# A change to a kernel

A Trainium2 kernel in raw Bass. Each change is traced through the code before it is run; then its result is given, and at the end why.

## The inputs

From the reference program:

~~~python
kernel_name = 'mk_decoder_postln_d1_seqx_r8_0bf160'
~~~

The reference program's inputs, by name, type and shape:

~~~text
x: float32 [8, 128, 512]
ctx_4096: float32 [8, 128, 512]
mask_1x1xSxS2_ff0: float32 [1, 1, 128, 128]
L0_xattn_q_proj_w: float32 [4096, 512]
L0_xattn_k_proj_w: float32 [1024, 512]
L0_xattn_v_proj_w: float32 [1024, 512]
L0_xattn_o_proj_w: float32 [512, 4096]
L0_xattn_q_norm_w: float32 [128]
L0_xattn_k_norm_w: float32 [128]
L0_ffn_gate_w: float32 [513, 3]
L0_ffn_gate_b: float32 [3]
L0_ffn_w1: float32 [3, 512, 512]
L0_ffn_b1: float32 [3, 512]
L0_ffn_w2: float32 [3, 512, 512]
L0_ffn_b2: float32 [3, 512]
~~~

## The kernel

This version passes the check below. Parts that the changes do not touch are left out, as marked.

~~~python
from contextlib import ExitStack
import concourse.bass as bass
from concourse import mybir
F32 = mybir.dt.float32
F32R = mybir.dt.float32r
ACT = mybir.ActivationFunctionType
ALU = mybir.AluOpType
AX = mybir.AxisListType.X
P = 128
B = 8
D = 512
KT = D // P
T = B * P
HALF_T = T // 2
G = 8
R = 4
CH = 8
CG = 4
GL = 16
CL = CG * GL
E = 3
VIS = int(P * 0.3)
EPS = 1e-5
NT = G * B
RING = 6
NR = 32
NB = P // NR
SELF_SCALE = float(P) ** -0.5
HEAD_SCALE = float(P) ** -0.5
class Chain:
    def __init__(self, eng, sem):
        self.eng, self.sem, self.base, self.n = eng, sem, 0, 0
    def __call__(self, ins):
        self.n += 1
        ins.then_inc(self.sem, 1)
        self.eng.wait_ge(self.sem, self.base + self.n)
class Semaphores:
    def __init__(self, sem):
# ... lines 39 to 78 left out
        self.q_squared = sem("q_squared")
# ... lines 80 to 83 left out
        self.s_max = sem("s_max")
        self.s_exp = sem("s_exp")
        self.s_rsum = sem("s_rsum")
        self.p_done = sem("p_done")
        self.p_turned = sem("p_turned")
        self.p_hi_done = sem("p_hi_done")
        self.p_lo_done = sem("p_lo_done")
        self.v_hi_done = sem("v_hi_done")
        self.v_lo_done = sem("v_lo_done")
        self.pv_done = sem("pv_done")
        self.at_hi_done = sem("at_hi_done")
        self.at_lo_done = sem("at_lo_done")
# ... lines 96 to 99 left out
        self.row_sums = sem("row_sums")
# ... lines 101 to 124 left out
        self.x_dma = [sem(f"x_dma{i}") for i in range(2)]
        self.q_out_dma = [sem(f"q_out_dma{i}") for i in range(2)]
        self.q_in_dma = [sem(f"q_in_dma{i}") for i in range(2)]
def after(eng, sem, value):
    if not isinstance(value, int) or value > 0:
        eng.wait_ge(sem, value)
def build(nc, x_nat, x_cols, x_rows, ctx_t, mask, wq_t, wkv_t, wo_t, qn_w, kn_w,
          gate_wt, gate_last, gate_bias, w1, b1_t, w2, b2, out, q_dram):
    with ExitStack() as stack:
        cur = [(nc.sbuf_base + 63) // 64 * 64]
        at = {}
        def sb(name, shape, dt=F32):
            size = 4
            for n in shape[1:]:
                size *= n
            at[name] = cur[0]
            t = nc.alloc_sbuf_tensor_at(name, shape, dt, offset=cur[0])
            cur[0] += (size + 31) // 32 * 32
            assert cur[0] <= nc.sbuf_usable_end, (name, cur[0])
            return t
        def bank(name):
            return stack.enter_context(nc.psum_tensor(name, [P, 512], F32))
        ident = sb("ident", [P, P])
# ... lines 148 to 170 left out
        rsum = sb("rsum", [P, R])
# ... lines 172 to 215 left out
        wo_hi_b = sb("wo_hi_b", [P, 2, D], F32R)
        wo_lo_b = sb("wo_lo_b", [P, 2, D], F32R)
        sx = sb("sx", [P, R, P])
        pr = sb("pr", [P, R, P])
        pt_hi = sb("pt_hi", [P, R, P], F32R)
        pt_lo = sb("pt_lo", [P, R, P], F32R)
        at_hi = sb("at_hi", [P, R, P], F32R)
        at_lo = sb("at_lo", [P, R, P], F32R)
        assert cur[0] <= at_k_only
        cur[0] = at_k_only
        v_hi = sb("v_hi", [P, B, P], F32R)
        v_lo = sb("v_lo", [P, B, P], F32R)
# ... lines 228 to 231 left out
        def wq_slot(m):
            n = m % RING
            if n < 4:
                return wq_hi_a[:, n, :], wq_lo_a[:, n, :]
            return wq_hi_b[:, n - 4, :], wq_lo_b[:, n - 4, :]
        def wo_slot(m):
            n = m % RING
            if n < 4:
                return wo_hi_a[:, n, :], wo_lo_a[:, n, :]
            return wo_hi_b[:, n - 4, :], wo_lo_b[:, n - 4, :]
        w1_hi, w1_lo, w2_hi, w2_lo = [None] * E, [None] * E, [None] * E, [None] * E
        def place(where, e, hi, lo, name):
            cur[0] = where
            hi[e] = sb(f"{name}_hi{e}", [P, KT, D], F32R)
            lo[e] = sb(f"{name}_lo{e}", [P, KT, D], F32R)
            return cur[0]
# ... lines 248 to 271 left out
        pb = [bank(f"bank{i}") for i in range(8)]
        K_BANKS = ((3, 4), (6, 7))
        X_BANKS = (0, 1, 2, 5)
        X2_BANKS = (7, 7, 2, 7, 2, 7, 2, 6)
        Q_BANKS = (2, 3)
        PV_BANK = 6
        Y_BANKS = (3, 4, 5, 7)
        s = Semaphores(lambda name: stack.enter_context(nc.semaphore(name)))
        N_CONST_DMA = 6
        block = stack.enter_context(nc.Block())
        FF = [(w, e, k) for e in range(E) for w in (0, 1) for k in range(KT)]
        ff_index = {wek: n for n, wek in enumerate(FF)}
        LAST = G * B - 1
        @block.sync
        def _(sp):
            def load_kv(n):
                raw_w = (wk_raw, wv_raw)[n // 8]
                sp.dma_start(raw_w[:, n % 4, bass.ts(n // 4 % 2, 512)], wkv_t[n]).then_inc(s.kv_dma[n], 16)
            def load_ctx(i):
                sp.dma_start(ctx_raw[:, i, 1, :], ctx_t[i]).then_inc(s.ctx_dma[i], 16)
            def load_cols(i):
                after(sp, s.a_scores, i - 1)
                sp.dma_start(cols[:, i % 2, :], x_cols[i]).then_inc(s.cols_dma[i % 2], 16)
            def load_rows(i):
                after(sp, s.a_msg, i - 1)
                sp.dma_start(rows[:, i % 2, :], x_rows[i]).then_inc(s.rows_dma[i % 2], 16)
            def load_x(half):
                c = slice(256 * half, 256 * half + 256)
                sp.dma_start(x1[:, :, c], x_nat[:, :, c].rearrange("b c l -> c b l")).then_inc(s.x_dma[half], 16)
# ... lines 301 to 323 left out
            for i in range(2, CH):
# ... lines 325 to 329 left out
                if i < 6:
                    load_kv(4 + 2 * i)
                    load_kv(5 + 2 * i)
            def load_wq(m):
                after(sp, s.wq_lo_done, m - 1)
                sp.dma_start(raw[:, m % 2, :], wq_t[m]).then_inc(s.wq_dma[m % 2], 16)
            def load_wo(m):
                after(sp, s.wo_lo_done, m - 1)
                sp.dma_start(raw[:, 2 + m % 2, :], wo_t[m]).then_inc(s.wo_dma[m % 2], 16)
            def turn_blocks(t):
                n = t % 2
                sp.wait_ge(s.q_blocked, t + 1)
                after(sp, s.q_in_dma[n], 16 * NB * (t // 2))
                sp.dma_start(q_dram[n], q_b[:, n, :]).then_inc(s.q_out_dma[n], 16)
                sp.wait_ge(s.q_out_dma[n], 16 * (t // 2 + 1))
                after(sp, s.s_done, t - 1)
                blocks = q_dram[n].rearrange("(i c) (j f) -> j c i f", i=NB, j=NB)
                for j in range(NB):
                    sp.dma_start(q_t[NR * j:NR * j + NR, n].rearrange("p (i r) h -> p i (r h)", i=NB),
                                 blocks[j]).then_inc(s.q_in_dma[n], 16)
            def load_ff(first, end):
                for n in range(first, end):
                    w, e, k = FF[n]
                    after(sp, s.ff_lo_done, n - 3)
                    sp.dma_start(raw[:, n % 4, :], (w1, w2)[w][e, k * P:(k + 1) * P, :]).then_inc(s.ff_dma[n % 4], 16)
            load_wq(0)
            load_wq(1)
            load_wo(0)
            load_wo(1)
            for m in range(2, 6):
                load_wq(m)
            turn_blocks(0)
            load_wo(2)
            turn_blocks(1)
            load_wo(3)
            for i in range(NT):
                g, j = i // B, i % B
                last = g == G - 1
                if i + 2 < NT:
                    turn_blocks(i + 2)
                if j == 0 and g:
                    load_wo(4 * g + 3)
                if j == 1 and not last:
                    load_wq(4 * g + 6)
                if j == 2 and not last:
                    load_wo(4 * g + 4)
                if j == 3 and not last:
                    load_wq(4 * g + 7)
                if j == 4 and not last:
                    load_wo(4 * g + 5)
                if j == 5 and not last:
                    load_wo(4 * g + 6)
                if j == 6 and g < G - 2:
                    load_wq(4 * g + 8)
                if j == 7 and g < G - 2:
                    load_wq(4 * g + 9)
                if last and j == 2:
                    sp.wait_ge(s.wq_lo_done, 4 * G)
                    sp.wait_ge(s.wo_lo_done, 4 * G)
                    load_ff(0, 4)
            sp.wait_ge(s.s_done, NT)
            for e in range(E):
                sp.dma_start(gate_b[:, e, :], gate_wt[e:e + 1, :].to_broadcast([P, D])).then_inc(s.gate_dma, 16)
            load_ff(4, 24)
            sp.wait_ge(s.at_lo_done, LAST + 1)
            sp.wait_ge(s.o_done, LAST + 1)
            for e in range(E):
                sp.dma_start(b2_b[:, e, :], b2[e:e + 1, :].to_broadcast([P, D])).then_inc(s.b2_dma, 16)
            for b in range(B):
                sp.wait_ge(s.ln_out, 2 * B + b + 1)
# ... lines 400 to 402 left out
        def _(pool):
            link = Chain(pool, s.pool_link)
            def keep(t, compare, base, pattern, per_partition):
                link(pool.affine_select(out=t, in_=t, compare_op=compare, fill=0.0, base=base,
                                        pattern=pattern, channel_multiplier=per_partition))
# ... lines 408 to 416 left out
            def rsqrt(dst, src, n):
                return pool.tensor_tensor(dst, src, neghalf[:, 0:n], ALU.pow)
            def split(hi, lo, raw, hi_done, lo_done, n):
                shape = list(raw.shape)
                unit = ones[:] if len(shape) == 2 else ones[:].unsqueeze(1)
                pool.tensor_tensor(hi, raw, unit.to_broadcast(shape), ALU.mult).then_inc(hi_done, 1)
                pool.wait_ge(hi_done, n + 1)
                pool.tensor_tensor(lo, raw, hi, ALU.subtract).then_inc(lo_done, 1)
            def split_ctx(i):
                pool.wait_ge(s.ctx_dma[i], 16)
                split(ctx_hl[:, i, 0, :], ctx_hl[:, i, 1, :], ctx_raw[:, i, 1, :], s.ctx_hi_done, s.ctx_lo_done, i)
# ... lines 428 to 436 left out
            def keys_rsqrt(i):
                pool.wait_ge(s.k_mean, i + 1)
                rsqrt(k_rstd[:], k_ms[:], G).then_inc(s.k_rsqrt, 1)
# ... lines 440 to 463 left out
            def ln_rsqrt_half(half):
                pool.wait_ge(s.ln_var, half + 1)
                b = slice(4 * half, 4 * half + 4)
                rsqrt(rstd[:, b], ve[:, b], 4).then_inc(s.ln_rstd, 1)
# ... lines 468 to 474 left out
            def split_v(g, half):
                b = slice(4 * half, 4 * half + 4)
                if g:
                    pool.wait_ge(s.pv_done, B * (g - 1) + 4 * half + 4)
                split(v_hi[:, b, :], v_lo[:, b, :], v_all[:, b, bass.ts(g, P)], s.v_hi_done, s.v_lo_done, 2 * g + half)
            def queries_rsqrt(t):
                pool.wait_ge(s.q_mean, t + 1)
                after(pool, s.s_masked, t - 1)
                rsqrt(q_rstd[:, t % 2, :], q_ms[:, t % 2, :], R).then_inc(s.q_rsqrt, 1)
# ... lines 484 to 491 left out
            def ln_rsqrt(n, b):
                pool.wait_ge(s.ln_var, n)
                rsqrt(rstd[:, b:b + 1], ve[:, b:b + 1], 1).then_inc(s.ln_rstd, 1)
            def split_ff(first, end):
                for n in range(first, end):
                    w, e, k = FF[n]
                    hi, lo = ((w1_hi, w1_lo), (w2_hi, w2_lo))[w]
                    pool.wait_ge(s.ff_dma[n % 4], 16 * (n // 4 + 1))
                    split(hi[e][:, k, :], lo[e][:, k, :], raw[:, n % 4, :], s.ff_hi_done, s.ff_lo_done, n)
# ... lines 501 to 542 left out
        def _(act):
            def copy(dst, src):
                return act.activation(dst, src, ACT.Copy)
            def split_kv(first, end):
                for n in range(first, end):
                    act.wait_ge(s.kv_dma[n], 16)
                    hi, raw_w = ((wk_hi, wk_raw), (wv_hi, wv_raw))[n // 8]
                    cols_ = bass.ts(n // 4 % 2, 512)
                    copy(hi[:, n % 4, cols_], raw_w[:, n % 4, cols_]).then_inc(s.kv_hi_done, 1)
            def self_exp(i):
                act.wait_ge(s.a_sub, i + 1)
                act.activation(sc_exp[:], sc_sub[:], ACT.Exp, scale=SELF_SCALE).then_inc(s.a_exp, 1)
            def save_probs(i):
                act.wait_ge(s.a_turned, i + 1)
                after(act, s.a_msg, i)
                copy(block_pt[:], pb[1][:]).then_inc(s.a_probs_t, 1)
            def square_keys(n, i, half):
                act.wait_ge(s.k_projected, n + 1)
                after(act, s.k_mean, i - 1)
                after(act, s.k_squared, n)
                for c in range(4):
                    ins = act.activation(junk[:, bass.ts(c, P)], pb[K_BANKS[i % 2][half]][:, bass.ts(c, P)], ACT.Square,
                                         accum_out=k_ss[:, i % 2, 4 * half + c:4 * half + c + 1])
                ins.then_inc(s.k_squared, 1)
            def save_keys(i, half):
                act.wait_ge(s.k_turned, 2 * i + half + 1)
                if i == 0 and half == 0:
                    act.wait_ge(s.wqk_done, 1)
                act.activation(k_t[:, 4 * half:4 * half + 4, bass.ts(i, P)], pb[5][:].rearrange("p (g t) -> p g t", g=4),
                               ACT.Copy, scale=wqk[:, 0:1]).then_inc(s.k_saved, 1)
            def save_values(i):
                act.wait_ge(s.v_done, 2 * i + 2)
                for half in range(2):
                    copy(v_all[:, i, bass.ts(half, 512)], pb[K_BANKS[i % 2][half]][:]).then_inc(s.v_saved, 1)
            def save_hi(n, b, hi, bank_):
                act.wait_ge(s.x_turned, B * n + b + 1)
                copy(hi[:, :, bass.ts(b, P)], pb[bank_][:].rearrange("p (k t) -> p k t", k=KT)).then_inc(s.x_hi_done, 1)
            split_kv(0, 4)
            self_exp(0)
# ... lines 582 to 618 left out
            def square_q(t):
                act.wait_ge(s.q_blocked, t + 1)
                after(act, s.q_mean, t - 1)
                after(act, s.q_squared, t)
                if t == 0:
                    act.wait_ge(s.k_squared, 2 * B)
                if t == LAST:
                    act.wait_ge(s.row_sums, 1)
                heads = lambda a: a.rearrange("p (j h c) -> p h j c", j=NB, h=R)
                for h in range(R):
                    ins = act.activation(heads(junk[:])[:, h], heads(pb[Q_BANKS[t % 2]][:])[:, h], ACT.Square,
                                         accum_out=q_ss[:, t % 2, h:h + 1])
                ins.then_inc(s.q_squared, 1)
            def exps(t):
                act.wait_ge(s.s_max, t + 1)
                for h in range(R):
                    ins = act.activation(sx[:, h, :], sx[:, h, :], ACT.Exp, bias=neg_max[:, h:h + 1],
                                         accum_out=esum[:, h:h + 1])
                ins.then_inc(s.s_exp, 1)
            def save_p(t):
                act.wait_ge(s.p_turned, t + 1)
                after(act, s.pv_done, t)
                copy(pt_hi[:], pb[1][:]).then_inc(s.p_hi_done, 1)
            def save_attention(t):
                act.wait_ge(s.pv_done, t + 1)
                after(act, s.o_done, t)
                copy(at_hi[:], pb[PV_BANK][:]).then_inc(s.at_hi_done, 1)
            def row_sum(b):
                act.wait_ge(s.ln_out, B + b + 1)
                act.wait_ge(s.q_squared, LAST if b == 0 else NT)
                after(act, s.row_sums, b)
                act.activation(junk[:], x1[:, b, :], ACT.Abs, accum_out=row_abs[:, b:b + 1]).then_inc(s.row_sums, 1)
            def save_x2(b):
                save_hi(1, b, x2_hi, X2_BANKS[b])
            square_q(0)
            save_values(B - 1)
            square_q(1)
            for i in range(NT):
                if i >= 2:
                    save_attention(i - 2)
                exps(i)
                if i >= 1:
                    save_p(i - 1)
                if i + 2 < NT:
                    square_q(i + 2)
                if i >= NT - 4:
                    if i == NT - 4:
                        act.wait_ge(s.v_lo_done, 2 * G)
                    save_x2(i - NT + 4)
                    row_sum(i - NT + 4)
            save_attention(LAST - 1)
            save_p(LAST)
            save_x2(4)
            row_sum(4)
            def activate(unit, m):
                e = unit % E
                n = KT * unit + m
                act.wait_ge(s.pre_done, n + 1)
                after(act, s.hid_lo_done, n - 1)
                func = (ACT.Tanh, ACT.Gelu, ACT.Silu)[e]
                act.activation(hid[:, m % 2, :], pb[m % 2][:], func, bias=b1_sb[:, e, m:m + 1]).then_inc(s.act_done, 1)
                act.wait_ge(s.act_done, n + 1)
                after(act, s.y_done, 4 * unit)
                copy(hid_hi[:, m, :], hid[:, m % 2, :]).then_inc(s.hid_hi_done, 1)
            activate(0, 0)
            save_attention(LAST)
            for m in range(1, KT):
                save_x2(4 + m)
                row_sum(4 + m)
                activate(0, m)
            for t in range(4):
                act.wait_ge(s.y_done, t + 1)
                copy(y_raw[:, t, :], pb[Y_BANKS[t]][:]).then_inc(s.y_saved, 1)
            for m in range(KT):
                activate(1, m)
# ... lines 694 to 699 left out
        def _(dve):
            link = Chain(dve, s.dve_link)
            def rest(lo, raw, hi):
                return dve.tensor_tensor(lo, raw, hi, ALU.subtract)
            def split_kv(first, end):
                for n in range(first, end):
                    dve.wait_ge(s.kv_hi_done, n + 1)
                    hi, lo, raw_w = ((wk_hi, wk_lo, wk_raw), (wv_hi, wv_lo, wv_raw))[n // 8]
                    cols_ = bass.ts(n // 4 % 2, 512)
                    rest(lo[:, n % 4, cols_], raw_w[:, n % 4, cols_], hi[:, n % 4, cols_]).then_inc(s.kv_lo_done, 1)
            def key_means(i):
                dve.wait_ge(s.k_squared, 3 if i == 0 else 2 * i + 2)
                after(dve, s.k_rsqrt, i)
                dve.tensor_scalar(k_ms[:], k_ss[:, i % 2, :], 1.0 / P, EPS, ALU.mult, ALU.add).then_inc(s.k_mean, 1)
            def norm_keys(i):
                dve.wait_ge(s.k_rsqrt, i + 1)
                after(dve, s.k_turned, 2 * i)
                for half in range(2):
                    g = slice(4 * half, 4 * half + 4)
                    ins = dve.tensor_tensor(k_raw[:, g, :], pb[K_BANKS[i % 2][half]][:].rearrange("p (g d) -> p g d", g=4),
                                            k_rstd[:, g].unsqueeze(2).to_broadcast([P, 4, P]), ALU.mult)
                ins.then_inc(s.k_normed, 1)
# ... lines 722 to 741 left out
            def add_messages(i):
                dve.wait_ge(s.a_msg, i + 1)
                if i % 4 == 0:
                    dve.wait_ge(s.x_dma[i // 4], 16)
                xs = x1[:, :, bass.ts(i, CL)]
                dve.scalar_tensor_tensor(out=xs, in0=xs, scalar=2.0, in1=pb[2][:].rearrange("p (l n) -> p n l", n=B),
                                         op0=ALU.mult, op1=ALU.add).then_inc(s.a_added, 1)
# ... lines 749 to 779 left out
            def ln_first(half):
                for b in range(4 * half, 4 * half + 4):
                    ins = dve.bn_aggr(mv[:, b, :], bn[:, b, :])
                link(ins)
                b = slice(4 * half, 4 * half + 4)
                dve.tensor_scalar(ve[:, b], mv[:, b, 1], EPS, None, ALU.add).then_inc(s.ln_var, 1)
# ... lines 786 to 791 left out
            def ln_stats(b):
                link(dve.bn_stats(bn[:, b, :], x1[:, b, :]))
                link(dve.bn_aggr(mv[:, b, :], bn[:, b, :]))
                dve.tensor_scalar(ve[:, b:b + 1], mv[:, b, 1:2], EPS, None, ALU.add).then_inc(s.ln_var, 1)
            def ln_apply(n, b):
                dve.wait_ge(s.ln_rstd, n)
                dve.tensor_scalar(x1[:, b, :], x1[:, b, :], mv[:, b, 0:1], rstd[:, b:b + 1],
                                  ALU.subtract, ALU.mult).then_inc(s.ln_out, 1)
            def save_lo(n, b, hi, lo, bank_):
                dve.wait_ge(s.x_hi_done, B * n + b + 1)
                cols_ = bass.ts(b, P)
                rest(lo[:, :, cols_], pb[bank_][:].rearrange("p (k t) -> p k t", k=KT), hi[:, :, cols_]).then_inc(s.x_lo_done, 1)
            norm_keys(B - 1)
            for b in range(4):
# ... lines 806 to 816 left out
            def mean_q(t):
                dve.wait_ge(s.q_squared, t + 1)
                after(dve, s.q_rsqrt, t - 1)
                dve.tensor_scalar(q_ms[:, t % 2, :], q_ss[:, t % 2, :], 1.0 / P, EPS, ALU.mult, ALU.add).then_inc(s.q_mean, 1)
            def block_q(t):
                dve.wait_ge(s.q_done, t + 1)
                after(dve, s.q_out_dma[t % 2], 16 * (t // 2))
                dve.transpose(out=q_b[:, t % 2, :].rearrange("p (j r h) -> p j h r", j=NB, h=R),
                              in_=pb[Q_BANKS[t % 2]][:].rearrange("p (j h c) -> p j h c", j=NB, h=R)).then_inc(s.q_blocked, 1)
            block_q(0)
            mean_q(0)
            block_q(1)
            def scores(t):
                dve.wait_ge(s.s_done, t + 1)
                after(dve, s.p_done, t)
                dve.wait_ge(s.q_rsqrt, t + 1)
                for h in range(R):
                    ins = dve.scalar_tensor_tensor(out=sx[:, h, :], in0=pb[0][:, bass.ts(h, P)],
                                                   scalar=q_rstd[:, t % 2, h:h + 1], in1=mask_sb[:],
                                                   op0=ALU.mult, op1=ALU.add)
                ins.then_inc(s.s_masked, 1)
                dve.wait_ge(s.s_masked, t + 1)
                dve.tensor_reduce(neg_max[:], sx[:], AX, ALU.max, negate=True).then_inc(s.s_max, 1)
            def normalise(t):
                dve.wait_ge(s.s_exp, t + 1)
                dve.reciprocal(rsum[:], esum[:]).then_inc(s.s_rsum, 1)
                dve.wait_ge(s.s_rsum, t + 1)
                after(dve, s.p_turned, t)
                dve.tensor_tensor(pr[:], sx[:], rsum[:].unsqueeze(2).to_broadcast([P, R, P]), ALU.mult).then_inc(s.p_done, 1)
            def p_rest(t):
                dve.wait_ge(s.p_hi_done, t + 1)
                rest(pt_lo[:], pb[1][:].rearrange("p (h t) -> p h t", h=R), pt_hi[:]).then_inc(s.p_lo_done, 1)
            def add_o(t):
                b = t % B
                dve.wait_ge(s.o_done, t + 1)
                dve.tensor_tensor(x1[:, b, :], x1[:, b, :], pb[4][:], ALU.add).then_inc(s.o_added, 1)
            def attention_rest(t):
                dve.wait_ge(s.at_hi_done, t + 1)
                rest(at_lo[:], pb[PV_BANK][:].rearrange("p (h t) -> p h t", h=R), at_hi[:]).then_inc(s.at_lo_done, 1)
            def x2_rest(b):
                save_lo(1, b, x2_hi, x2_lo, X2_BANKS[b])
            def stats_when_added(b):
                dve.wait_ge(s.o_added, LAST - B + b + 2)
                ln_stats(b)
            for i in range(NT):
                b = i - NT + 6
                if i + 1 < NT:
                    mean_q(i + 1)
                if i >= 2:
                    attention_rest(i - 2)
                scores(i)
                if b >= 1:
                    ln_apply(2 + b, b - 1)
                if i + 2 < NT:
                    block_q(i + 2)
                normalise(i)
                if i >= 1:
                    p_rest(i - 1)
                if i >= NT - 4:
                    x2_rest(i - NT + 4)
                if i >= 2:
                    add_o(i - 2)
                if b >= 0:
                    stats_when_added(b)
            attention_rest(LAST - 1)
            p_rest(LAST)
            ln_apply(8, 5)
            x2_rest(4)
            add_o(LAST - 1)
            stats_when_added(B - 2)
            attention_rest(LAST)
            def hid_rest(unit, m):
                dve.wait_ge(s.hid_hi_done, KT * unit + m + 1)
                rest(hid_lo[:, m, :], hid[:, m % 2, :], hid_hi[:, m, :]).then_inc(s.hid_lo_done, 1)
            hid_rest(0, 0)
            ln_apply(9, 6)
            x2_rest(5)
            add_o(LAST)
            stats_when_added(B - 1)
            hid_rest(0, 1)
            x2_rest(6)
            ln_apply(10, 7)
            hid_rest(0, 2)
            x2_rest(7)
            hid_rest(0, 3)
            dve.wait_ge(s.gate_dma, 16 * E)
            dve.wait_ge(s.ln_out, 2 * B)
            dve.wait_ge(s.row_sums, B)
            dve.wait_ge(s.o_done, LAST + 1)
            for i in range(E * B):
                e, b = i // B, i % B
# ... lines 908 to 960 left out
            def weigh(unit, t, src):
                b, e = 4 * (unit // E) + t, unit % E
                return dve.scalar_tensor_tensor(out=x1[:, b, :], in0=src, scalar=coef[:, e, b:b + 1],
                                                in1=x1[:, b, :], op0=ALU.mult, op1=ALU.add)
            def add_y(unit, t):
                if unit:
                    dve.wait_ge(s.y_done, 4 * unit + t + 1)
                else:
                    dve.wait_ge(s.y_saved, t + 1)
                weigh(unit, t, pb[Y_BANKS[t]][:] if unit else y_raw[:, t, :]).then_inc(s.y_added, 1)
# ... lines 971 to 992 left out
        def _(pe):
            def three(out_ap, pairs):
                n = 3 * len(pairs)
                i = 0
                for w_hi, w_lo, m_hi, m_lo in pairs:
                    for w, m in ((w_hi, m_hi), (w_hi, m_lo), (w_lo, m_hi)):
                        ins = pe.matmul(out_ap, w, m, start=(i == 0), stop=(i == n - 1))
                        i += 1
                return ins
# ... lines 1002 to 1010 left out
            def keys(i, half):
                pe.wait_ge(s.ctx_lo_done, i + 1)
                after(pe, s.k_normed, i - 1)
                project(wk_hi, wk_lo, i, half, K_BANKS[i % 2][half], 1 + 4 * half if i == 0 else 0).then_inc(s.k_projected, 1)
            def values(i, half):
                if i < 2:
                    pe.wait_ge(s.k_normed, 7 + i)
                else:
                    pe.wait_ge(s.v_saved, 2 * i - 3 + half)
                project(wv_hi, wv_lo, i, half, K_BANKS[i % 2][half], 9 + 4 * half if i == 0 else 0).then_inc(s.v_done, 1)
            def turn_keys(i, half):
                pe.wait_ge(s.k_normed, i + 1)
                after(pe, s.k_saved, 2 * i + half)
                for c in range(4):
                    ins = pe.transpose(pb[5][:, bass.ts(c, P)], k_raw[:, 4 * half + c, :], ident[:])
                ins.then_inc(s.k_turned, 1)
            def self_scores(i):
                pe.wait_ge(s.cols_dma[i % 2], 16 * (i // 2) + 16)
                after(pe, s.a_extracted, i)
                for c in range(CG):
                    w = cols[:, i % 2, bass.ts(c, P)]
                    ins = pe.matmul(pb[0][:, bass.ts(c, P)], w, w, start=True, stop=True)
                ins.then_inc(s.a_scores, 1)
            def turn_probs(i):
                pe.wait_ge(s.a_probs, i + 1)
                after(pe, s.a_probs_t, i)
                for c in range(CG):
                    ins = pe.transpose(pb[1][:, bass.ts(c, P)], block_p[:, c, :], ident[:])
                ins.then_inc(s.a_turned, 1)
            def messages(i):
                pe.wait_ge(s.a_probs_t, i + 1)
                pe.wait_ge(s.rows_dma[i % 2], 16 * (i // 2) + 16)
                after(pe, s.a_added, i)
                for c in range(CG):
                    ins = pe.matmul(pb[2][:, bass.ts(c, P)], rows[:, i % 2, bass.ts(c, P)], block_pt[:, c, :],
                                    start=True, stop=True)
                ins.then_inc(s.a_msg, 1)
            def turn_x(b):
                pe.wait_ge(s.ln_out, b + 1)
                if b == 3:
                    pe.wait_ge(s.k_saved, 2 * B)
                after(pe, s.x_lo_done, b - 3)
                for k in range(KT):
                    ins = pe.transpose(pb[X_BANKS[b % 4]][:, bass.ts(k, P)], x1[:, b, bass.ts(k, P)], ident[:])
                ins.then_inc(s.x_turned, 1)
# ... lines 1056 to 1085 left out
            for i in range(3, 7):
# ... lines 1087 to 1089 left out
                values(i, 1)
            def turn_x2(b):
                pe.wait_ge(s.ln_out, B + b + 1)
                if b == 1:
                    pe.wait_ge(s.x_lo_done, B + 1)
                elif b == 2:
                    pe.wait_ge(s.q_squared, NT - 1)
                elif b > 2:
                    pe.wait_ge(s.x_lo_done, B + b - 1)
                for k in range(KT):
                    ins = pe.transpose(pb[X2_BANKS[b]][:, bass.ts(k, P)], x1[:, b, bass.ts(k, P)], ident[:])
                ins.then_inc(s.x_turned, 1)
            def queries(t):
                g, b = t // B, t % B
                if t == 0:
                    pe.wait_ge(s.x_lo_done, B)
                if t == 1:
                    pe.wait_ge(s.v_saved, 2 * B - 2)
                after(pe, s.q_squared, t - 1)
                tok = bass.ts(b, P)
                for k in range(KT):
                    if b == 0:
                        pe.wait_ge(s.wq_lo_done, KT * g + k + 1)
                    hi, lo = wq_slot(KT * g + k)
                    bank_ = pb[Q_BANKS[t % 2]][:]
                    pe.matmul(bank_, x_hi[:, k, tok], hi, start=(k == 0), stop=False)
                    pe.matmul(bank_, x_hi[:, k, tok], lo, start=False, stop=False)
                    ins = pe.matmul(bank_, x_lo[:, k, tok], hi, start=False, stop=(k == KT - 1))
                    if b == B - 1 and k < KT - 1:
                        ins.then_inc(s.wq_used, 1)
                ins.then_inc(s.q_done, 1)
            def scores(t):
                g, b = t // B, t % B
                pe.wait_ge(s.q_in_dma[t % 2], 16 * NB * (t // 2 + 1))
                after(pe, s.s_masked, t)
                for h in range(R):
                    ins = pe.matmul(pb[0][:, bass.ts(h, P)], q_t[:, t % 2, :, h], k_t[:, g, bass.ts(b, P)],
                                    start=True, stop=True)
                ins.then_inc(s.s_done, 1)
            def turn_p(t):
                pe.wait_ge(s.p_done, t + 1)
                after(pe, s.p_lo_done, t)
                for h in range(R):
                    ins = pe.transpose(pb[1][:, bass.ts(h, P)], pr[:, h, :], ident[:])
                ins.then_inc(s.p_turned, 1)
            def attend(t):
                g, b = t // B, t % B
                pe.wait_ge(s.p_lo_done, t + 1)
                pe.wait_ge(s.v_lo_done, 2 * g + 1 + b // 4)
                if t:
                    pe.wait_ge(s.at_lo_done, t)
                else:
                    pe.wait_ge(s.v_saved, 2 * B)
                flat = lambda a: a[:].rearrange("p h t -> p (h t)")
                three(pb[PV_BANK][:], [(v_hi[:, b, :], v_lo[:, b, :], flat(pt_hi), flat(pt_lo))]).then_inc(s.pv_done, 1)
            def project_out(t):
                g, b = t // B, t % B
                pe.wait_ge(s.at_lo_done, t + 1)
                after(pe, s.o_added, t)
                for h in range(R):
                    if b == 0:
                        pe.wait_ge(s.wo_lo_done, R * g + h + 1)
                    hi, lo = wo_slot(R * g + h)
                    pe.matmul(pb[4][:], at_hi[:, h, :], hi, start=(h == 0), stop=False)
                    pe.matmul(pb[4][:], at_hi[:, h, :], lo, start=False, stop=False)
                    ins = pe.matmul(pb[4][:], at_lo[:, h, :], hi, start=False, stop=(h == R - 1))
                    if b == B - 1 and h < R - 1:
                        ins.then_inc(s.wo_used, 1)
                ins.then_inc(s.o_done, 1)
            queries(0)
            values(B - 1, 0)
            values(B - 1, 1)
            queries(1)
            pe.wait_ge(s.consts, 2)
            for i in range(NT):
                scores(i)
                if i + 2 < NT:
                    queries(i + 2)
                if i >= NT - 4:
                    turn_x2(i - NT + 4)
                if i >= 1:
                    turn_p(i - 1)
                if i >= 2:
                    project_out(i - 2)
                if i >= 1:
                    attend(i - 1)
            def before_activation(unit, m):
                half, e = unit // E, unit % E
                n = KT * unit + m
                pe.wait_ge(s.ff_lo_done, ff_index[0, e, KT - 1] + 1)
                pe.wait_ge(s.x_lo_done, B + 4 + 4 * half)
                after(pe, s.act_done, n - 1)
                cols_ = bass.ts(half, HALF_T)
                three(pb[m % 2][:], [(w1_hi[e][:, k, bass.ts(m, P)], w1_lo[e][:, k, bass.ts(m, P)],
                                      x2_hi[:, k, cols_], x2_lo[:, k, cols_]) for k in range(KT)]).then_inc(s.pre_done, 1)
            def output(e, m, t, finish):
                for i, (w, r) in enumerate(((hid_hi, w2_hi), (hid_hi, w2_lo), (hid_lo, w2_hi))):
                    ins = pe.matmul(pb[Y_BANKS[t]][:], w[:, m, bass.ts(t, P)], r[e][:, m, :],
                                    start=(m == 0 and i == 0), stop=(finish and i == 2))
                if finish:
                    ins.then_inc(s.y_done, 1)
            turn_p(LAST)
            turn_x2(4)
            before_activation(0, 0)
            attend(LAST)
            project_out(LAST - 1)
            project_out(LAST)
            turn_x2(5)
            before_activation(0, 1)
            turn_x2(6)
            before_activation(0, 2)
            turn_x2(7)
            before_activation(0, 3)
            pe.wait_ge(s.o_added, NT)
            for unit in range(2 * E):
                e = unit % E
# ... lines 1206 to 1213 left out
                if unit < 2 * E - 1:
                    for m in range(KT):
# ... lines 1216 to 1222 left out
                        if unit == 0 and m == 0:
                            pe.wait_ge(s.row_sums, B)
                            pe.wait_ge(s.x_lo_done, 2 * B)
                            pe.matmul(pb[2][:, 0:B], text_mean[:], row_abs[:], start=True, stop=True)
# ... lines 1227 to 1234 left out
def kernel(**inputs):
# ... lines 1236 to 1258 left out
    aps = [nc.dram_tensor(n, v.shape, F32, kind="ExternalInput").ap() for n, v in arrays.items()]
    out = nc.dram_tensor("out", (B, P, D), F32, kind="ExternalOutput").ap()
    q_dram = nc.dram_tensor("q_dram", (2, P, R * P), F32).ap()
    build(nc, *aps, out, q_dram)
    r = run(nc, [arrays], core_ids=[0])
    return r.results[0]["out"]
~~~

## The check

Each version is built for the chip and then run in the instruction-level simulator with its race detector on. The run must end, and the outputs must be finite and agree with the reference within bounds. A version can fail by a data race, a semaphore race, a deadlock, NaN or inf, wrong values, a read of memory that it has not written, or a refusal by the build. The simulator fills memory that was never written with NaN and refuses most reads of bytes that still belong to an earlier tile.

## Change 1, to the kernel above

~~~diff
--- before.py
+++ after.py
@@ -84,8 +84,8 @@
         self.s_max = sem("s_max")
         self.s_exp = sem("s_exp")
         self.s_rsum = sem("s_rsum")
-        self.p_done = sem("p_done")
-        self.p_turned = sem("p_turned")
+        self.p_normed = sem("p_normed")
+        self.p_blocked = sem("p_blocked")
         self.p_hi_done = sem("p_hi_done")
         self.p_lo_done = sem("p_lo_done")
         self.v_hi_done = sem("v_hi_done")
@@ -125,11 +125,13 @@
         self.x_dma = [sem(f"x_dma{i}") for i in range(2)]
         self.q_out_dma = [sem(f"q_out_dma{i}") for i in range(2)]
         self.q_in_dma = [sem(f"q_in_dma{i}") for i in range(2)]
+        self.p_out_dma = [sem(f"p_out_dma{i}") for i in range(2)]
+        self.p_in_dma = [sem(f"p_in_dma{i}") for i in range(2)]
 def after(eng, sem, value):
     if not isinstance(value, int) or value > 0:
         eng.wait_ge(sem, value)
 def build(nc, x_nat, x_cols, x_rows, ctx_t, mask, wq_t, wkv_t, wo_t, qn_w, kn_w,
-          gate_wt, gate_last, gate_bias, w1, b1_t, w2, b2, out, q_dram):
+          gate_wt, gate_last, gate_bias, w1, b1_t, w2, b2, out, q_dram, p_dram):
     with ExitStack() as stack:
         cur = [(nc.sbuf_base + 63) // 64 * 64]
         at = {}
@@ -216,11 +218,12 @@
         wo_hi_b = sb("wo_hi_b", [P, 2, D], F32R)
         wo_lo_b = sb("wo_lo_b", [P, 2, D], F32R)
         sx = sb("sx", [P, R, P])
-        pr = sb("pr", [P, R, P])
-        pt_hi = sb("pt_hi", [P, R, P], F32R)
-        pt_lo = sb("pt_lo", [P, R, P], F32R)
+        p_b = sb("p_b", [P, R * P])
+        pt_hi = sb("pt_hi", [P, R * P], F32R)
+        pt_lo = sb("pt_lo", [P, R * P], F32R)
         at_hi = sb("at_hi", [P, R, P], F32R)
         at_lo = sb("at_lo", [P, R, P], F32R)
+        pt = sb("pt", [P, 2, R * P])
         assert cur[0] <= at_k_only
         cur[0] = at_k_only
         v_hi = sb("v_hi", [P, B, P], F32R)
@@ -336,17 +339,32 @@
             def load_wo(m):
                 after(sp, s.wo_lo_done, m - 1)
                 sp.dma_start(raw[:, 2 + m % 2, :], wo_t[m]).then_inc(s.wo_dma[m % 2], 16)
-            def turn_blocks(t):
+            def q_out(t):
                 n = t % 2
                 sp.wait_ge(s.q_blocked, t + 1)
                 after(sp, s.q_in_dma[n], 16 * NB * (t // 2))
                 sp.dma_start(q_dram[n], q_b[:, n, :]).then_inc(s.q_out_dma[n], 16)
+            def q_in(t):
+                n = t % 2
                 sp.wait_ge(s.q_out_dma[n], 16 * (t // 2 + 1))
                 after(sp, s.s_done, t - 1)
                 blocks = q_dram[n].rearrange("(i c) (j f) -> j c i f", i=NB, j=NB)
                 for j in range(NB):
                     sp.dma_start(q_t[NR * j:NR * j + NR, n].rearrange("p (i r) h -> p i (r h)", i=NB),
                                  blocks[j]).then_inc(s.q_in_dma[n], 16)
+            def p_out(t):
+                n = t % 2
+                sp.wait_ge(s.p_blocked, t + 1)
+                after(sp, s.p_in_dma[n], 16 * NB * (t // 2))
+                sp.dma_start(p_dram[n], p_b[:]).then_inc(s.p_out_dma[n], 16)
+            def p_in(t):
+                n = t % 2
+                sp.wait_ge(s.p_out_dma[n], 16 * (t // 2 + 1))
+                after(sp, s.p_lo_done, t - 1)
+                blocks = p_dram[n].rearrange("(i c) (j f) -> j c i f", i=NB, j=NB)
+                for j in range(NB):
+                    sp.dma_start(pt[NR * j:NR * j + NR, n].rearrange("p (i f) -> p i f", i=NB),
+                                 blocks[j]).then_inc(s.p_in_dma[n], 16)
             def load_ff(first, end):
                 for n in range(first, end):
                     w, e, k = FF[n]
@@ -358,39 +376,48 @@
             load_wo(1)
             for m in range(2, 6):
                 load_wq(m)
-            turn_blocks(0)
+            q_out(0)
+            q_in(0)
             load_wo(2)
-            turn_blocks(1)
+            q_out(1)
+            q_in(1)
             load_wo(3)
+            q_out(2)
+            q_in(2)
             for i in range(NT):
                 g, j = i // B, i % B
-                last = g == G - 1
-                if i + 2 < NT:
-                    turn_blocks(i + 2)
-                if j == 0 and g:
-                    load_wo(4 * g + 3)
-                if j == 1 and not last:
+                if i + 3 < NT:
+                    q_out(i + 3)
+                p_out(i)
+                p_in(i)
+                if i + 3 < NT:
+                    q_in(i + 3)
+                if j == 0 and g < G - 1:
                     load_wq(4 * g + 6)
-                if j == 2 and not last:
+                if j == 1 and g < G - 1:
                     load_wo(4 * g + 4)
-                if j == 3 and not last:
+                if j == 2 and g < G - 1:
                     load_wq(4 * g + 7)
-                if j == 4 and not last:
+                if j == 3 and g < G - 1:
                     load_wo(4 * g + 5)
-                if j == 5 and not last:
+                if j == 4 and g < G - 1:
                     load_wo(4 * g + 6)
+                if j == 5 and g < G - 2:
+                    load_wq(4 * g + 8)
                 if j == 6 and g < G - 2:
-                    load_wq(4 * g + 8)
-                if j == 7 and g < G - 2:
                     load_wq(4 * g + 9)
-                if last and j == 2:
+                if j == 7 and g < G - 1:
+                    load_wo(4 * g + 7)
+                if i == NT - 6:
                     sp.wait_ge(s.wq_lo_done, 4 * G)
                     sp.wait_ge(s.wo_lo_done, 4 * G)
                     load_ff(0, 4)
+                if i == NT - 2:
+                    load_ff(4, 6)
             sp.wait_ge(s.s_done, NT)
             for e in range(E):
                 sp.dma_start(gate_b[:, e, :], gate_wt[e:e + 1, :].to_broadcast([P, D])).then_inc(s.gate_dma, 16)
-            load_ff(4, 24)
+            load_ff(6, 24)
             sp.wait_ge(s.at_lo_done, LAST + 1)
             sp.wait_ge(s.o_done, LAST + 1)
             for e in range(E):
@@ -622,8 +649,6 @@
                 after(act, s.q_squared, t)
                 if t == 0:
                     act.wait_ge(s.k_squared, 2 * B)
-                if t == LAST:
-                    act.wait_ge(s.row_sums, 1)
                 heads = lambda a: a.rearrange("p (j h c) -> p h j c", j=NB, h=R)
                 for h in range(R):
                     ins = act.activation(heads(junk[:])[:, h], heads(pb[Q_BANKS[t % 2]][:])[:, h], ACT.Square,
@@ -635,17 +660,23 @@
                     ins = act.activation(sx[:, h, :], sx[:, h, :], ACT.Exp, bias=neg_max[:, h:h + 1],
                                          accum_out=esum[:, h:h + 1])
                 ins.then_inc(s.s_exp, 1)
+            def normalise(t):
+                act.wait_ge(s.s_rsum, t + 1)
+                for h in range(R):
+                    ins = act.activation(sx[:, h, :], sx[:, h, :], ACT.Copy, scale=rsum[:, h:h + 1])
+                ins.then_inc(s.p_normed, 1)
             def save_p(t):
-                act.wait_ge(s.p_turned, t + 1)
+                act.wait_ge(s.p_in_dma[t % 2], 16 * NB * (t // 2 + 1))
                 after(act, s.pv_done, t)
-                copy(pt_hi[:], pb[1][:]).then_inc(s.p_hi_done, 1)
+                copy(pt_hi[:], pt[:, t % 2, :]).then_inc(s.p_hi_done, 1)
             def save_attention(t):
                 act.wait_ge(s.pv_done, t + 1)
                 after(act, s.o_done, t)
-                copy(at_hi[:], pb[PV_BANK][:]).then_inc(s.at_hi_done, 1)
+                copy(at_hi[:].rearrange("p h (i r) -> p i h r", i=NB),
+                     pb[PV_BANK][:].rearrange("p (i h r) -> p i h r", i=NB, h=R)).then_inc(s.at_hi_done, 1)
             def row_sum(b):
                 act.wait_ge(s.ln_out, B + b + 1)
-                act.wait_ge(s.q_squared, LAST if b == 0 else NT)
+                act.wait_ge(s.q_squared, NT)
                 after(act, s.row_sums, b)
                 act.activation(junk[:], x1[:, b, :], ACT.Abs, accum_out=row_abs[:, b:b + 1]).then_inc(s.row_sums, 1)
             def save_x2(b):
@@ -653,23 +684,24 @@
             square_q(0)
             save_values(B - 1)
             square_q(1)
+            square_q(2)
             for i in range(NT):
                 if i >= 2:
                     save_attention(i - 2)
                 exps(i)
-                if i >= 1:
+                normalise(i)
+                if 1 <= i < LAST:
                     save_p(i - 1)
-                if i + 2 < NT:
-                    square_q(i + 2)
+                if i + 3 < NT:
+                    square_q(i + 3)
                 if i >= NT - 4:
                     if i == NT - 4:
                         act.wait_ge(s.v_lo_done, 2 * G)
                     save_x2(i - NT + 4)
                     row_sum(i - NT + 4)
-            save_attention(LAST - 1)
-            save_p(LAST)
             save_x2(4)
             row_sum(4)
+            save_p(LAST - 1)
             def activate(unit, m):
                 e = unit % E
                 n = KT * unit + m
@@ -680,12 +712,20 @@
                 act.wait_ge(s.act_done, n + 1)
                 after(act, s.y_done, 4 * unit)
                 copy(hid_hi[:, m, :], hid[:, m % 2, :]).then_inc(s.hid_hi_done, 1)
+            act.wait_ge(s.p_blocked, NT)
             activate(0, 0)
+            save_attention(LAST - 1)
+            save_p(LAST)
+            activate(0, 1)
+            save_x2(5)
+            row_sum(5)
             save_attention(LAST)
-            for m in range(1, KT):
-                save_x2(4 + m)
-                row_sum(4 + m)
-                activate(0, m)
+            activate(0, 2)
+            save_x2(6)
+            row_sum(6)
+            activate(0, 3)
+            save_x2(7)
+            row_sum(7)
             for t in range(4):
                 act.wait_ge(s.y_done, t + 1)
                 copy(y_raw[:, t, :], pb[Y_BANKS[t]][:]).then_inc(s.y_saved, 1)
@@ -826,9 +866,10 @@
             block_q(0)
             mean_q(0)
             block_q(1)
+            block_q(2)
             def scores(t):
                 dve.wait_ge(s.s_done, t + 1)
-                after(dve, s.p_done, t)
+                after(dve, s.p_blocked, t)
                 dve.wait_ge(s.q_rsqrt, t + 1)
                 for h in range(R):
                     ins = dve.scalar_tensor_tensor(out=sx[:, h, :], in0=pb[0][:, bass.ts(h, P)],
@@ -837,22 +878,26 @@
                 ins.then_inc(s.s_masked, 1)
                 dve.wait_ge(s.s_masked, t + 1)
                 dve.tensor_reduce(neg_max[:], sx[:], AX, ALU.max, negate=True).then_inc(s.s_max, 1)
-            def normalise(t):
+            def row_recip(t):
                 dve.wait_ge(s.s_exp, t + 1)
                 dve.reciprocal(rsum[:], esum[:]).then_inc(s.s_rsum, 1)
-                dve.wait_ge(s.s_rsum, t + 1)
-                after(dve, s.p_turned, t)
-                dve.tensor_tensor(pr[:], sx[:], rsum[:].unsqueeze(2).to_broadcast([P, R, P]), ALU.mult).then_inc(s.p_done, 1)
+            def block_probs(t):
+                dve.wait_ge(s.p_normed, t + 1)
+                after(dve, s.p_out_dma[(t - 1) % 2], 16 * ((t + 1) // 2))
+                dve.transpose(out=p_b[:].rearrange("p (j h r) -> p h j r", j=NB, h=R),
+                              in_=sx[:].rearrange("p h (j c) -> p h j c", j=NB)).then_inc(s.p_blocked, 1)
             def p_rest(t):
                 dve.wait_ge(s.p_hi_done, t + 1)
-                rest(pt_lo[:], pb[1][:].rearrange("p (h t) -> p h t", h=R), pt_hi[:]).then_inc(s.p_lo_done, 1)
+                rest(pt_lo[:], pt[:, t % 2, :], pt_hi[:]).then_inc(s.p_lo_done, 1)
             def add_o(t):
                 b = t % B
                 dve.wait_ge(s.o_done, t + 1)
                 dve.tensor_tensor(x1[:, b, :], x1[:, b, :], pb[4][:], ALU.add).then_inc(s.o_added, 1)
             def attention_rest(t):
                 dve.wait_ge(s.at_hi_done, t + 1)
-                rest(at_lo[:], pb[PV_BANK][:].rearrange("p (h t) -> p h t", h=R), at_hi[:]).then_inc(s.at_lo_done, 1)
+                heads = "p h (i r) -> p i h r"
+                rest(at_lo[:].rearrange(heads, i=NB), pb[PV_BANK][:].rearrange("p (i h r) -> p i h r", i=NB, h=R),
+                     at_hi[:].rearrange(heads, i=NB)).then_inc(s.at_lo_done, 1)
             def x2_rest(b):
                 save_lo(1, b, x2_hi, x2_lo, X2_BANKS[b])
             def stats_when_added(b):
@@ -862,15 +907,16 @@
                 b = i - NT + 6
                 if i + 1 < NT:
                     mean_q(i + 1)
+                scores(i)
                 if i >= 2:
                     attention_rest(i - 2)
-                scores(i)
                 if b >= 1:
                     ln_apply(2 + b, b - 1)
-                if i + 2 < NT:
-                    block_q(i + 2)
-                normalise(i)
-                if i >= 1:
+                row_recip(i)
+                if i + 3 < NT:
+                    block_q(i + 3)
+                block_probs(i)
+                if 1 <= i < LAST:
                     p_rest(i - 1)
                 if i >= NT - 4:
                     x2_rest(i - NT + 4)
@@ -878,27 +924,28 @@
                     add_o(i - 2)
                 if b >= 0:
                     stats_when_added(b)
-            attention_rest(LAST - 1)
-            p_rest(LAST)
-            ln_apply(8, 5)
-            x2_rest(4)
-            add_o(LAST - 1)
-            stats_when_added(B - 2)
-            attention_rest(LAST)
             def hid_rest(unit, m):
                 dve.wait_ge(s.hid_hi_done, KT * unit + m + 1)
                 rest(hid_lo[:, m, :], hid[:, m % 2, :], hid_hi[:, m, :]).then_inc(s.hid_lo_done, 1)
+            x2_rest(4)
+            ln_apply(8, 5)
+            p_rest(LAST - 1)
             hid_rest(0, 0)
+            attention_rest(LAST - 1)
+            p_rest(LAST)
+            add_o(LAST - 1)
+            stats_when_added(B - 2)
+            x2_rest(5)
+            attention_rest(LAST)
+            hid_rest(0, 1)
             ln_apply(9, 6)
-            x2_rest(5)
+            hid_rest(0, 2)
             add_o(LAST)
             stats_when_added(B - 1)
-            hid_rest(0, 1)
             x2_rest(6)
             ln_apply(10, 7)
-            hid_rest(0, 2)
+            hid_rest(0, 3)
             x2_rest(7)
-            hid_rest(0, 3)
             dve.wait_ge(s.gate_dma, 16 * E)
             dve.wait_ge(s.ln_out, 2 * B)
             dve.wait_ge(s.row_sums, B)
@@ -1126,12 +1173,6 @@
                     ins = pe.matmul(pb[0][:, bass.ts(h, P)], q_t[:, t % 2, :, h], k_t[:, g, bass.ts(b, P)],
                                     start=True, stop=True)
                 ins.then_inc(s.s_done, 1)
-            def turn_p(t):
-                pe.wait_ge(s.p_done, t + 1)
-                after(pe, s.p_lo_done, t)
-                for h in range(R):
-                    ins = pe.transpose(pb[1][:, bass.ts(h, P)], pr[:, h, :], ident[:])
-                ins.then_inc(s.p_turned, 1)
             def attend(t):
                 g, b = t // B, t % B
                 pe.wait_ge(s.p_lo_done, t + 1)
@@ -1140,8 +1181,7 @@
                     pe.wait_ge(s.at_lo_done, t)
                 else:
                     pe.wait_ge(s.v_saved, 2 * B)
-                flat = lambda a: a[:].rearrange("p h t -> p (h t)")
-                three(pb[PV_BANK][:], [(v_hi[:, b, :], v_lo[:, b, :], flat(pt_hi), flat(pt_lo))]).then_inc(s.pv_done, 1)
+                three(pb[PV_BANK][:], [(v_hi[:, b, :], v_lo[:, b, :], pt_hi[:], pt_lo[:])]).then_inc(s.pv_done, 1)
             def project_out(t):
                 g, b = t // B, t % B
                 pe.wait_ge(s.at_lo_done, t + 1)
@@ -1160,19 +1200,18 @@
             values(B - 1, 0)
             values(B - 1, 1)
             queries(1)
+            queries(2)
             pe.wait_ge(s.consts, 2)
             for i in range(NT):
                 scores(i)
-                if i + 2 < NT:
-                    queries(i + 2)
+                if i >= 2:
+                    attend(i - 2)
+                if i + 3 < NT:
+                    queries(i + 3)
                 if i >= NT - 4:
                     turn_x2(i - NT + 4)
-                if i >= 1:
-                    turn_p(i - 1)
                 if i >= 2:
                     project_out(i - 2)
-                if i >= 1:
-                    attend(i - 1)
             def before_activation(unit, m):
                 half, e = unit // E, unit % E
                 n = KT * unit + m
@@ -1188,18 +1227,18 @@
                                     start=(m == 0 and i == 0), stop=(finish and i == 2))
                 if finish:
                     ins.then_inc(s.y_done, 1)
-            turn_p(LAST)
             turn_x2(4)
             before_activation(0, 0)
+            attend(LAST - 1)
+            before_activation(0, 1)
+            project_out(LAST - 1)
+            turn_x2(5)
             attend(LAST)
-            project_out(LAST - 1)
+            before_activation(0, 2)
             project_out(LAST)
-            turn_x2(5)
-            before_activation(0, 1)
             turn_x2(6)
-            before_activation(0, 2)
+            before_activation(0, 3)
             turn_x2(7)
-            before_activation(0, 3)
             pe.wait_ge(s.o_added, NT)
             for unit in range(2 * E):
                 e = unit % E
@@ -1259,6 +1298,7 @@
     aps = [nc.dram_tensor(n, v.shape, F32, kind="ExternalInput").ap() for n, v in arrays.items()]
     out = nc.dram_tensor("out", (B, P, D), F32, kind="ExternalOutput").ap()
     q_dram = nc.dram_tensor("q_dram", (2, P, R * P), F32).ap()
-    build(nc, *aps, out, q_dram)
+    p_dram = nc.dram_tensor("p_dram", (2, P, R * P), F32).ap()
+    build(nc, *aps, out, q_dram, p_dram)
     r = run(nc, [arrays], core_ids=[0])
     return r.results[0]["out"]
~~~

### Trace

1. Hunks in order.
 - Semaphores: `p_done`, `p_turned` go; `p_normed`, `p_blocked`, `p_out_dma[2]`, `p_in_dma[2]` come.
 - SBUF: `pr` becomes `p_b` (2 KiB), `pt_hi`/`pt_lo` become flat, `pt` (4 KiB, two slots) is appended.
 - SP: `turn_blocks` splits into `q_out`/`q_in`; `p_out`/`p_in` are new; queries run three ahead; weight loads move one trip earlier; `load_ff(4, 6)` moves to i = 62.
 - ACT: `square_q` loses a `row_sums` wait; `normalise` arrives; `save_p` reads `pt`; `save_attention` permutes columns; tail reordered.
 - DVE: `row_recip`, `block_probs`; `p_rest` reads `pt`; `scores` precedes `attention_rest`; tail reordered.
 - PE: `turn_p` goes; `attend(i - 2)` moves ahead of `queries(i + 3)`; tail reordered.
 - Host: `p_dram` with two slots.

2. Layout of the new path. `dve.transpose` reads `sx` as p h j c and writes `p_b` as (j h r), so p_b[32i+c, 128j+32h+r] = sx[32i+r, h, 32j+c]. `blocks[j]` is (c, i, f), and it lands in pt[32j+c, n, 128i+f]. Therefore pt[key, (i h r)] is the probability of query 32i+r in head h. `attend` yields bank 6 as [d, (i h r)], and `save_attention` writes it to `at_hi` at h, (i r). `attention_rest` uses the same map. The values agree.

3. Operands. The transpose has three free dims on both sides, with 32-wide blocks innermost. `ACT.Copy` with `scale=rsum[:, h:h + 1]` is a per-partition scale, which the Trainium skill's ScalarE page gives as an ordinary pointer operand. `attention_rest` has three free dims per operand; the skill names three 3-D patterns for `s3s3d3_tt`, with the partition taken from dim 0 separately. The `pt` DMA keeps partitions in dim 0 and moves 512-byte runs. Legal as printed.

4. Does single-buffered `p_b` get overwritten early? `block_probs(t)` waits `p_out_dma[(t - 1) % 2]` at 16 * ((t + 1) // 2): t=0 none; t=1 slot 0 at 16; t=2 slot 1 at 16; t=3 slot 0 at 32; t=63 slot 0 at 512, which is `p_out(62)`. Each is the preceding store. Closed.

5. Are `pt` and `p_dram` reused safely? `p_in(t)` waits `p_lo_done` t-1, so `p_rest(t-2)` has finished; it waited for `save_p(t-2)`, the other reader. `p_out(t)` waits 64*(t//2) on its slot, so all four earlier reads have ended. `pt_hi` is guarded by `pv_done`, and `pt_lo` follows through `p_hi_done`. Closed.

6. Can a DMA wait be met by a later transfer? The skill warns of this when two transfers share a semaphore. `p_in(t+2)` starts only after `p_lo_done` ≥ t+1, hence after ACT passed its wait for t. `p_out(t+2)` needs `p_blocked` t+3, after DVE passed `block_probs(t+1)`. `q_in(t+2)` needs `s_done` t+1. Each wait asks for a full total, 64 for the four loads. No such meeting.

7. `sx`, `esum`, `rsum`. `exps(t)` ends in `s_exp`, DVE reciprocates, ACT `normalise` waits `s_rsum`, DVE transposes after `p_normed`. `scores(t+1)` waits `p_blocked` t+1. The next reciprocal is behind `block_probs(t)`, which has waited for the ACT reader of `rsum`. Closed.

8. Three queries ahead with two banks and two `q_b` slots. `queries(2)` writes bank 2 after `q_squared` ≥ 1, and `square_q(0)` itself waited for `block_q(0)`. `block_q(2)` waits `q_out_dma[0]` ≥ 16. `square_q(3)` needs `q_mean` ≥ 2, from `mean_q(1)` at DVE trip 0. `q_in(2)` before the SP loop needs `s_done` ≥ 1, and `scores(0)` needs only `q_in(0)`. At the end, `queries(63)` is at i = 60. The two-slot buffers hold.

9. A middle trip, i = 20. PE: `scores(20)` needs `q_in(20)`, issued at SP trip 17; `attend(18)` needs `p_rest(18)` from DVE trip 19; `queries(23)` needs `square_q(21)` from ACT trip 18; `project_out(18)` needs `attention_rest(18)`, placed after DVE `scores(20)`. DVE `block_q(23)` needs `q_out(21)` from SP trip 18. SP `q_in(23)` needs `scores(21)`, which needs DVE `scores(20)` and PE trip 20, neither held by SP. No cycle in the printed streams.

10. Weights and Pool. `load_wq(4g+8)` at j=5 needs split 4g+6, whose slot frees when `queries(8g+7)` runs, now PE trip 8g+4. `queries(8g+8)` runs at trip 8g+5 and needs split 4g+7. Could Pool place that split behind `queries_rsqrt(8g+7)`, which needs `mean_q` of DVE trip 8g+6? That order would form a cycle, but Pool's calls are left out and unchanged, so it stays a risk and not a finding. `load_wo(31)` comes at i=55, and `wo_lo_done` 32 needs group 6's last projection, PE trip 57, before SP's wait at 58.

11. Does `load_ff(4, 6)` stall SP at i=62? It needs `ff_lo_done` 1 and 2. `p_out(62)` and `p_in(62)` are already issued. PE `scores(63)` and DVE `block_probs(63)` need nothing from SP trip 63. In the passing order `before_activation(0, 0)` needed four splits before `attend(LAST)`, so those splits could not depend on that attend. This closes.

12. Tail banks. Removing `turn_p(LAST)` removes its `p_done` wait. Is bank 0 still read by `scores(63)` when `before_activation(0, 0)` writes? It waits `x_lo_done` ≥ 12, from `x2_rest(3)` after DVE `scores(63)`. Bank 1 has no reader left from attention. `turn_x2(7)` on bank 6 follows `project_out(63)`, which waits `at_lo_done` 64. `turn_x2(2)` on bank 2 waits `q_squared` 63. Ordered.

13. Tail deadlock. ACT `save_p(62)` needs `pv_done` 62, from `attend(61)` in PE trip 63. DVE `p_rest(62)` follows `ln_apply(8, 5)`, whose stats ended trip 63. `attend(62)` then runs; `save_attention(62)` and `attention_rest(62)` allow `project_out(62)`. `save_p(63)`, `p_rest(63)`, `attend(63)` follow, with `turn_x2(5)` supplied by ln_out 14. `activate(0, 2)` needs `hid_lo_done` 1. `add_o(63)` has `project_out(63)` before it; `x2_rest(6)` comes before `ln_apply(10, 7)`, which only `turn_x2(7)` needs. The chain ends.

14. `hid` may share bytes with the attention buffers; its placement is not printed. `act.wait_ge(s.p_blocked, NT)` covers `sx` before slot 0, and `save_p(LAST)`, which waits for the full `p_in_dma`, comes before slot 1 is written, so `p_b` has left by then. `hid_hi`/`hid_lo` placement is unseen. The removed `row_sums` wait protected `junk`; `square_q(63)` now comes before `row_sum(0)`, which waits `q_squared` 64.

15. Space grows by 4 KiB below `at_k_only`; the total cannot be formed here. No fault is established. The riskiest new access is the DVE write of `p_b` against its outgoing DMA, closed by `after(dve, s.p_out_dma[(t - 1) % 2], 16 * ((t + 1) // 2))`. The forecast is a pass, with the residual risk in Pool's unprinted order and unseen aliases.

Verdict before the run: it passes the check (chance of passing: 73 in 100).

### Result

The version passed the check. It also gave the right result on a Trainium2 chip.

## Why change 1 passed

A near version deadlocked:

~~~text
DeadlockException: Deadlock detected!
simulate(): machine quiescent with 27 timeline(s) still parked — deadlock:
  core 0 I-1459: parked on SemWait { wait: SyncWait { sync_type: semaphore, id: 149, ant_name: Some("p_blocked"), wait_mode: sem_ge_imm, wait_value: Some(62), wait_reg: None }, receive_overhead_ns: 0 }
  core 0 I-2192: parked on SemWait { wait: SyncWait { sync_type: semaphore, id: 126, ant_name: Some("ln_var"), wait_mode: sem_ge_imm, wait_value: Some(5), wait_reg: None }, receive_overhead_ns: 35 }
[cut]
~~~

From that version to this one:

~~~diff
--- before.py
+++ after.py
@@ -650,6 +650,4 @@
                 if t == 0:
                     act.wait_ge(s.k_squared, 2 * B)
-                if t == LAST:
-                    act.wait_ge(s.row_sums, 1)
                 heads = lambda a: a.rearrange("p (j h c) -> p h j c", j=NB, h=R)
                 for h in range(R):
@@ -679,5 +677,5 @@
             def row_sum(b):
                 act.wait_ge(s.ln_out, B + b + 1)
-                act.wait_ge(s.q_squared, LAST if b == 0 else NT)
+                act.wait_ge(s.q_squared, NT)
                 after(act, s.row_sums, b)
                 act.activation(junk[:], x1[:, b, :], ACT.Abs, accum_out=row_abs[:, b:b + 1]).then_inc(s.row_sums, 1)
~~~

The place most easily broken is the scratch `junk`, written by both `square_q` and `row_sum` on ACT. Formerly `square_q(63)` was issued at trip 61, after `row_sum(0)` at trip 60, so `act.wait_ge(s.row_sums, 1)` could be met. Running queries three ahead moves `square_q(63)` to trip 60, ahead of `row_sum(0)` in the same trip.

The near version kept that wait. ACT then waited for an increment that only a later instruction of its own stream makes: the deciding rule, taken from the code, is that this cannot end.

The message fits. With ACT stopped there, `exps(61)` never issues, so `p_blocked` stops at 61; the wait for 62 is likely SP's `p_out(61)`. `save_x2(0)` never runs, so DVE stops at `x2_rest(0)` before `stats_when_added(2)`; `ln_var` stays at 4 and the wait for 5 is likely Pool's `ln_rsqrt`. The excerpt shows no parked ACT wait, so that link is traced.

This version reverses the order: the wait is gone, and `act.wait_ge(s.q_squared, NT)` holds every `row_sum` until all 64 squares have finished. Beyond ACT's own earlier squares, `square_q(63)` waits only for `block_q(63)` and `mean_q(61)`, both ahead of `x2_rest(0)` in DVE trip 60. Removing the wait while keeping `LAST` is not run.

The trace in hindsight. Step 14 decides it: `square_q(63)` precedes `row_sum(0)`, which waits for 64. It treats the removed wait only as protection of `junk` and does not say that keeping it would stop ACT; step 15 names the `p_b` store as riskiest instead.

Step 13 is false in "which only `turn_x2(7)` needs": `row_sum(7)` waits `ln_out` 16, and DVE waits `2 * B`. Both come after `turn_x2(7)` can proceed, so its conclusion stands.

Step 10 rests on Pool's left-out order, step 11 on the unprinted `split_ff` calls and step 14 on unprinted `hid` placement. The simulator pass settles those doubts for the checker; the separate chip run gave the right result.

To carry over. When a software pipeline is deepened by a trip, recheck each semaphore wait whose increment comes from the same engine: the incrementing instruction must still be issued earlier, and if the order flips, the guard on the shared scratch must flip with it.
